# A change to a kernel

A Trainium2 kernel in raw Bass. Each change is traced through the code before it is run; then its result is given, and at the end why.

## The inputs

The reference program's inputs, by name, type and shape:

~~~text
L0_attn_a_x: float32 [8, 512, 128]
L0_attn_a_W_in: float32 [128, 128]
L0_attn_a_Kx: float32 [64, 1, 3]
L0_attn_a_Kz: float32 [64, 1, 3]
L0_attn_a_W_xproj: float32 [24, 64]
L0_attn_a_W_dt: float32 [64, 8]
L0_attn_a_b_dt: float32 [64]
L0_attn_a_A_log: float32 [64, 8]
L0_attn_a_D: float32 [64]
L0_attn_a_W_out: float32 [128, 128]
L0_attn_b_Wq: float32 [128, 128]
L0_attn_b_bq: float32 [128]
L0_attn_b_Wk: float32 [128, 128]
L0_attn_b_bk: float32 [128]
L0_attn_b_Wv: float32 [128, 128]
L0_attn_b_bv: float32 [128]
L0_attn_b_Wo: float32 [128, 128]
L0_attn_b_bo: float32 [128]
L0_ffn_w_router: float32 [128, 8]
L0_ffn_w_gating: float32 [128, 8]
L0_ffn_w_gate: float32 [8, 128, 512]
L0_ffn_w_up: float32 [8, 128, 512]
L0_ffn_w_down: float32 [8, 512, 128]
~~~

## The kernel

This version passes the check below. Parts that the changes do not touch are left out, as marked.

~~~python
import contextlib
import numpy as np
import concourse.bass as bass
from concourse import mybir
from concourse.alu_op_type import AluOpType as ALU
F32 = mybir.dt.float32
F32R = mybir.dt.float32r
ACT = mybir.ActivationFunctionType
AX = mybir.AxisListType.X
B, L, D = 8, 512, 128
P = 128
TT = L // P
INNER, DSTATE, DTRANK = 64, 8, 8
KT = INNER * DSTATE // P
HEADS, HD = 16, 8
CHUNK, LEFT = 10, 25
QT = 100
NQT = -(-L // QT)
KW = QT + LEFT + 1
E, F = 8, 512
NCH = E * F // P
CPE = F // P
LAG = 4
EPS = 1e-5
NEG = -1e30
ORDER = [(0, 1), (1, 1), (2, 1)] + [p for b in range(3, B) for p in ((b - 3, 2), (b, 1))] + [(b, 2) for b in (5, 6, 7)]
MAIN_OF = {p: m for m, p in enumerate(ORDER)}
NM = len(ORDER)
NC = NCH * NM
SETUP = 36
NXB = 4
NH, NU_R = 6, 3
T_HEAD = [-10.5, 18] + [NCH * m - 16 for m in range(2, NM)]
T_FIN = [NCH * (m + 1) + 5 for m in range(NM)]
def _ssm_slots(i):
    if i == 0:
        return dict(ln=-32, win=-31, dt=-27, k=(-25.5, -22.5, -19.5, -16.5), y=-11.5)
# ... lines 38 to 43 left out
T_SSM = [_ssm_slots(i) for i in range(B)]
T_ATT = [38 + 55 * b for b in range(B)]
ATT_PACE = [2.2] + [3.0] * (B - 2) + [2.2]
_COLS = {}
def _layout():
    at = 0
# ... lines 50 to 58 left out
NPACK = _layout()
NRAW = _COLS["w_in"][0]
def build(nc, x_d, pack_d, wg_d, wu_d, wd_d, out_d):
    ctx = contextlib.ExitStack()
    with ctx:
        def sb(name, shape, dt=F32):
            return ctx.enter_context(nc.sbuf_tensor(name, shape, dt))
        def sem(name):
            s = ctx.enter_context(nc.semaphore(name))
            sems.append(s)
            return s
        sems = []
        pack = sb("pack", [P, NPACK - NRAW])
        def pk(name):
            at, n = _COLS[name]
            return pack[:, at - NRAW:at - NRAW + n] if at >= NRAW else raw[:, at:at + n]
        wg = [sb(f"w_gate_{v}", [P, NCH, P], F32R) for v in ("hi", "lo")]
        wu = [sb(f"w_up_{v}", [P, NCH, P], F32R) for v in ("hi", "lo")]
        wd = sb("w_down", [P, NCH, P])
# ... lines 78 to 81 left out
        wdt = [sb(f"w_dt_{v}", [P, P], F32R) for v in ("hi", "lo")]
        neg_a = sb("neg_a", [P, KT])
        half = sb("half", [P, TT])
        xb = [sb(f"x{i}", [P, TT, D]) for i in range(NXB)]
        ffn_out = sb("ffn_out", [P, L])
        fx = [sb(f"ffn_x{s}", [P, L]) for s in range(2)]
        fxh = [sb(f"ffn_x_hi{s}", [P, L], F32R) for s in range(2)]
        fxl = [sb(f"ffn_x_lo{s}", [P, L], F32R) for s in range(2)]
        mixT = [sb(f"mix_t{s}", [E, L]) for s in range(2)]
        mix_b = sb("mix_rows", [P, 2, L])
        h_b = sb("h", [P, NH, L])
        u_b = sb("u", [P, NU_R, L])
        xe = sb("xe", [P, L])
        xeh = sb("xe_hi", [P, 2, L], F32R)
        xel = sb("xe_lo", [P, 2, L], F32R)
        ln_buf = {k: (sb(f"bn6_{k}", [P, TT, 6]), sb(f"mv_{k}", [P, TT, 2]), sb(f"rstd_{k}", [P, TT]))
                  for k in ("ssm_ln", "att_ln", "ffn_ln")}
        lg = sb("route", [P, TT, 2, E])
        lmax = sb("route_max", [P, TT, 2])
        cw = sb("mix", [P, TT, E])
        cws = sb("mix_sums", [P, TT, 4])
        arena = sb("arena", [P, 8, L])
        xb2, zb, delta, tot, cv, sxT = (arena[:, i, :] for i in range(6))
        btile, ctile = arena[:, 6, :], arena[:, 7, :]
        bc_t = sb("bc_rows", [2 * DSTATE, L])
        x_raw = arena[:, 3, :].rearrange("p (t d) -> p t d", t=TT)
        dec = arena[:, 4:6, :]
        xn_ssm = arena[:, 0, :].rearrange("p (t d) -> p t d", t=TT)
        raw = arena[:, :, :].rearrange("p a b -> p (a b)")[:, 6 * L:6 * L + NRAW]
        xs = sb("xs_lo", [P, L], F32R)[:, :]
        xsm = arena[:, 2, :].bitcast(F32R)
        NU = 8 * KW
        N_V, N_S = NQT * HEADS * 9, max(2 * NU, 4 * L)
        with contextlib.ExitStack() as shared:
            qk_s = shared.enter_context(nc.sbuf_tensor("qk_parts", [P, 2, 2, L], F32R))
# ... lines 117 to 127 left out
        XW = L + 2
        with contextlib.ExitStack() as shared:
            ax = shared.enter_context(nc.sbuf_tensor("attn_x", [P, 2, XW], F32R))
# ... lines 131 to 135 left out
        pg = [ctx.enter_context(nc.psum_tensor(f"pg{i}", [P, L], F32)) for i in range(2)]
        pu = [ctx.enter_context(nc.psum_tensor(f"pu{i}", [P, L], F32)) for i in range(2)]
        pd = ctx.enter_context(nc.psum_tensor("pd", [P, L], F32))
        att_ps = [ctx.enter_context(nc.psum_tensor(f"att_ps{i}", [P, L], F32)) for i in range(2)]
        side_ps = [ctx.enter_context(nc.psum_tensor("side_ps", [P, L], F32))]
# ... lines 141 to 144 left out
        pads_set, bias_full = sem("pads_set"), sem("bias_full")
        g_full, u_full, gate_done, h_done = sem("g_full"), sem("u_full"), sem("gate_done"), sem("h_done")
        gated, u_done = sem("gated"), sem("u_done")
        down_done, ffn_ready = sem("down_done"), sem("ffn_ready")
        xe_done, xeh_done, xel_done = sem("xe_done"), sem("xeh_done"), sem("xel_done")
        mix_moved = [sem("mix_moved0"), sem("mix_moved1")]
        att_full, att_free = ([sem(f"att_{v}{i}") for i in range(2)] for v in ("full", "free"))
        side_full, side_free = [sem("side_full")], [sem("side_free")]
        ln_sems = {k: (sem(f"{k}_stats"), sem(f"{k}_rstd"), sem(f"{k}_rows")) for k in ("ssm_ln", "att_ln", "ffn_ln")}
        fx_hi, fx_f32, route_exp, mix_ready = sem("fx_hi"), sem("fx_f32"), sem("route_exp"), sem("mix_ready")
        silu_x, xs_m, xs_done = sem("silu_x"), sem("xs_m"), sem("xs_done")
        dt_soft, delta_done = sem("dt_soft"), sem("delta_done")
        bx_done, dec_exp, scan_done = sem("bx_done"), sem("dec_exp"), sem("scan_done")
        y_part, y_done, b_moved, c_moved = sem("y_part"), sem("y_done"), sem("b_moved"), sem("c_moved")
# ... lines 159 to 167 left out
            def wait(self):
                self.eng.wait_ge(self.s, self.n)
# ... lines 170 to 175 left out
            def at(self, name):
                u, n = self.n[name], len(self.banks)
                return u % n, u // n + 1
            def take(self, pe, name):
                u = self.n[name] = len(self.n)
                i, turn = self.at(name)
                if turn > 1:
                    pe.wait_ge(self.freed[i], turn - 1)
                return self.banks[i]
            def ps(self, name):
                return self.banks[self.at(name)[0]]
            def fill(self, ins, name):
                ins.then_inc(self.full[self.at(name)[0]], 1)
            def wait(self, eng, name):
                i, turn = self.at(name)
                eng.wait_ge(self.full[i], turn)
            def free(self, ins, name):
                ins.then_inc(self.freed[self.at(name)[0]], 1)
            def wait_free(self, eng, name):
                i, turn = self.at(name)
                eng.wait_ge(self.freed[i], turn)
# ... lines 197 to 202 left out
        def tok(rows_d, i):
            return rows_d[i].rearrange("(t p) d -> p t d", p=P)
        def rows(x):
            return x[:, :, :].rearrange("p t d -> p (t d)")
        ident = pk("ident")
        xn_head = ffn_out[:, :].rearrange("p (t d) -> p t d", t=TT)
        def norm_dve(dve, link, kind, k, x, xn):
            stats, rstd_done, out = ln_sems[kind]
            bn6, mv, rstd = ln_buf[kind]
            for t in range(TT):
                link.count(nc.vector.bn_stats(bn6[:, t, :], x[:, t, :]))
            link.wait()
            for t in range(TT):
                nc.vector.bn_aggr(mv[:, t, :], bn6[:, t, :]).then_inc(stats, 1)
            yield
            dve.wait_ge(rstd_done, k + 1)
            for t in range(TT):
                nc.vector.tensor_scalar(xn[:, t, :], x[:, t, :], mv[:, t, 0:1], rstd[:, t:t + 1],
                                        ALU.subtract, ALU.mult).then_inc(out, 1)
        def norm_pool(pool, link, kind, k):
# ... lines 223 to 226 left out
            nc.gpsimd.tensor_tensor(rstd[:, :], rstd[:, :], half[:, :], ALU.pow).then_inc(rstd_done, 1)
        def norm_pe(pe, b, kind, k, name, xn):
            ps = b.take(pe, name)
            pe.wait_ge(ln_sems[kind][2], TT * (k + 1))
            for t in range(TT):
                last = nc.tensor.transpose(ps[:, t * P:(t + 1) * P], xn[:, t, :], ident)
            b.fill(last, name)
        class Finish:
            @staticmethod
            def pe(pe, link, m):
                yield T_FIN[m]
                ps = b.take(pe, ("fin", m))
                pe.wait_ge(ffn_ready, m + 1)
                for t in range(TT):
                    last = nc.tensor.transpose(ps[:, t * P:(t + 1) * P], ffn_out[:, t * P:(t + 1) * P], ident)
                b.fill(last, ("fin", m))
            @staticmethod
            def dve(dve, link, m):
                yield T_FIN[m] + 1
                x = rows(xb[ORDER[m][0] % NXB])
                b.wait(dve, ("fin", m))
                b.free(nc.vector.tensor_tensor(x, b.ps(("fin", m))[:, :], x, ALU.add), ("fin", m))
                b.wait_free(dve, ("fin", m))
        class Head:
            @staticmethod
            def pe(pe, link, m):
                t0, slot = T_HEAD[m], m % 2
                yield t0 + 2.5
                norm_pe(pe, b, "ffn_ln", m, ("ln2", m), xn_head)
                yield t0 + 4.5
                name = ("route", m)
                ps = b.take(pe, name)
                pe.wait_ge(fx_f32, m + 1)
                for t in range(TT):
                    last = nc.tensor.matmul(ps[:, t * 2 * E:(t + 1) * 2 * E], fx[slot][:, t * P:(t + 1) * P],
                                            pk("w_route"), start=True, stop=True)
                b.fill(last, name)
                yield t0 + 8.5
                name = ("mixT", m)
                ps = b.take(pe, name)
                pe.wait_ge(mix_ready, m + 1)
                for t in range(TT):
                    last = nc.tensor.transpose(ps[0:E, t * P:(t + 1) * P], cw[:, t, :], ident)
                b.fill(last, name)
            @staticmethod
            def act(act, link, m):
                t0, slot = T_HEAD[m], m % 2
                yield t0 + 3
                b.wait(act, ("ln2", m))
                ps = b.ps(("ln2", m))
                nc.scalar.copy(fx[slot][:, :], ps[:, :]).then_inc(fx_f32, 1)
                nc.scalar.copy(fxh[slot][:, :], ps[:, :]).then_inc(fx_hi, 1)
                yield t0 + 6
                b.wait_free(act, ("route", m))
                nc.scalar.activation(lg[:, :, 0, :], lg[:, :, 0, :], ACT.Exp).then_inc(route_exp, 1)
                nc.scalar.activation(lg[:, :, 1, :], lg[:, :, 1, :], ACT.Exp, scale=10.0).then_inc(route_exp, 1)
                yield t0 + 9
                b.wait(act, ("mixT", m))
                b.free(nc.scalar.copy(mixT[slot][:, :], b.ps(("mixT", m))[0:E, :]), ("mixT", m))
            @staticmethod
            def dve(dve, link, m):
                t0, slot = T_HEAD[m], m % 2
                yield t0
                for _ in norm_dve(dve, link, "ffn_ln", m, xb[ORDER[m][0] % NXB], xn_head):
                    yield t0 + 1.5
                yield t0 + 3.5
                dve.wait_ge(fx_hi, m + 1)
                b.free(nc.vector.tensor_tensor(fxl[slot][:, :], b.ps(("ln2", m))[:, :],
                                               fxh[slot][:, :].bitcast(F32), ALU.subtract), ("ln2", m))
                yield t0 + 5
                name = ("route", m)
                b.wait(dve, name)
                lps = b.ps(name)[:, 0:TT * 2 * E].rearrange("p (t k e) -> p t k e", t=TT, k=2)
                link(nc.vector.reduce_max(lmax[:, :, :], lps, AX))
                b.free(nc.vector.tensor_tensor(lg[:, :, :, :], lps,
                                               lmax[:, :, :].unsqueeze(3).broadcast_to([P, TT, 2, E]), ALU.subtract), name)
                yield t0 + 7
                dve.wait_ge(route_exp, 2 * (m + 1))
                link.count(nc.vector.reduce_sum(cws[:, :, 0:2], lg[:, :, :, :], AX))
                link(nc.vector.tensor_tensor(cw[:, :, :], lg[:, :, 0, :], lg[:, :, 1, :], ALU.mult))
                link.count(nc.vector.tensor_tensor(cws[:, :, 2], cws[:, :, 0], cws[:, :, 1], ALU.mult))
                link(nc.vector.reduce_sum(cws[:, :, 3], cw[:, :, :], AX))
                link(nc.vector.scalar_tensor_tensor(cws[:, :, 2], cws[:, :, 2], 1e-9, cws[:, :, 3], ALU.mult, ALU.add))
                link(nc.vector.reciprocal(cws[:, :, 2], cws[:, :, 2]))
                nc.vector.tensor_tensor(cw[:, :, :], cw[:, :, :], cws[:, :, 2].unsqueeze(2).broadcast_to([P, TT, E]),
                                        ALU.mult).then_inc(mix_ready, 1)
            @staticmethod
            def pool(pool, link, m):
                yield T_HEAD[m]
                norm_pool(pool, link, "ffn_ln", m)
        class Ssm:
            @staticmethod
            def pe(pe, link, i):
                at = T_SSM[i]
                yield at["ln"]
                norm_pe(pe, b, "ssm_ln", i, ("ln1", i), xn_ssm)
                yield at["win"]
                ps = b.take(pe, ("win", i))
                b.wait_free(pe, ("ln1", i))
                b.fill(nc.tensor.matmul(ps[:, :], pk("w_in"), sxT, start=True, stop=True), ("win", i))
                yield at["dt"]
                pe.wait_ge(xs_done, i + 1)
                ps = b.take(pe, ("dt", i))
                for v in range(2):
                    last = nc.tensor.matmul(ps[:, :], wdt[v][:, :], xs, start=v == 0, stop=v == 1)
                b.fill(last, ("dt", i))
                ps = b.take(pe, ("bc", i))
                for v in range(2):
                    last = nc.tensor.matmul(ps[0:2 * DSTATE, :], wbc[v][:, :], xs, start=v == 0, stop=v == 1)
                b.fill(last, ("bc", i))
                yield at["y"]
                ps = b.take(pe, ("y", i))
                pe.wait_ge(y_done, KT * (i + 1))
                for t in range(TT):
                    out = ps[:, t * P:(t + 1) * P]
                    nc.tensor.matmul(out, tot[:, t * P:(t + 1) * P], pk("w_out_y"), start=True, stop=False)
                    last = nc.tensor.matmul(out, zb[0:INNER, t * P:(t + 1) * P], pk("w_out_z")[0:INNER, :],
                                            start=False, stop=True)
                b.fill(last, ("y", i))
# ... lines 346 to 363 left out
                b.free(nc.scalar.activation(bc_t[:, :], b.ps(("bc", i))[0:2 * DSTATE, :], ACT.Tanh,
                                            scale=pk("bc_sign")[0:2 * DSTATE, :]), ("bc", i))
# ... lines 366 to 373 left out
            def dve(dve, link, i):
# ... lines 375 to 414 left out
                b.wait(dve, ("y", i))
                dve.wait_ge(res_loaded[i % NXB], 16 * (i // NXB + 1))
                b.free(nc.vector.tensor_tensor(x, b.ps(("y", i))[:, :], x, ALU.add), ("y", i))
                b.wait_free(dve, ("y", i))
            @staticmethod
            def sp(sp, link, i):
                at = T_SSM[i]
                for k in range(KT):
                    yield at["k"][k]
                    if k == 0:
                        b.wait_free(sp, ("bc", i))
                    if KT * i + k:
                        sp.wait_ge(scan_done, KT * i + k)
                    sp.dma_start(btile, bc_t[2 * k:2 * k + 2, :].unsqueeze(1).broadcast_to([2, INNER, L])).then_inc(b_moved, 16)
                    yield at["k"][k] + 2
                    if KT * i + k:
                        sp.wait_ge(y_done, KT * i + k)
                    sp.dma_start(ctile, bc_t[DSTATE + 2 * k:DSTATE + 2 * k + 2, :].unsqueeze(1)
                                 .broadcast_to([2, INNER, L])).then_inc(c_moved, 16)
            @staticmethod
            def pool(pool, link, i):
                at = T_SSM[i]
                yield at["ln"] - 2
                norm_pool(pool, link, "ssm_ln", i)
                for k in range(KT):
                    yield at["k"][k] + 1.5
                    pool.wait_ge(b_moved, 16 * (KT * i + k + 1))
                    nc.gpsimd.tensor_tensor(btile, btile, xb2, ALU.mult).then_inc(bx_done, 1)
                    yield at["k"][k] + 3.5
                    pool.wait_ge(c_moved, 16 * (KT * i + k + 1))
                    pool.wait_ge(scan_done, KT * i + k + 1)
                    nc.gpsimd.tensor_tensor(ctile, ctile, dec[:, k % 2, :], ALU.mult).then_inc(y_part, 1)
        UNITS = [(i, p) for i in range(NQT) for p in range(2)]
        NUNIT = len(UNITS)
# ... lines 449 to 452 left out
        class Att:
            @staticmethod
            def at(j, n):
                return T_ATT[j] + 9.5 + n * ATT_PACE[j]
# ... lines 457 to 569 left out
            def dve(dve, link, j):
                at, t0 = (lambda n: Att.at(j, n)), T_ATT[j]
                x = xb[j % NXB]
                yield t0
                for _ in norm_dve(dve, link, "att_ln", j, x, xn_att):
                    yield t0 + 2
                yield t0 + 5
                dve.wait_ge(x_hi, j + 1)
# ... lines 578 to 652 left out
            def pool(pool, link, j):
                x = xb[j % NXB]
                yield T_ATT[j]
                norm_pool(pool, link, "att_ln", j)
                yield T_ATT[j] + 9
                pool.wait_ge(ln_sems["att_ln"][2], TT * (j + 1))
                nc.gpsimd.tensor_tensor(x[:, :, :], x[:, :, :], pk("b_o").unsqueeze(1).broadcast_to([P, TT, D]),
                                        ALU.add).then_inc(x2_bias, 1)
                for n in range(NUNIT):
                    i, p = UNITS[n]
                    nq, nk, _, _ = size(i)
                    yield Att.at(j, n + 2 / 3)
                    pool.wait_ge(s_max, NUNIT * j + n + 1)
                    for rr in range(2):
                        u = s_u[n % 2][0:nq, rr, :, 0:nk]
                        ins = nc.gpsimd.tensor_tensor(u, u, smax[0:nq, rr, :].unsqueeze(2).broadcast_to([nq, 4, nk]),
                                                      ALU.subtract)
                        if rr == 0:
                            link(ins)
                        else:
                            ins.then_inc(s_sub, 1)
        def load_x(sp, link, i):
            yield T_SSM[i]["ln"] - 3
            if i:
                b.wait(sp, ("y", i - 1))
            sp.dma_start(x_raw[:, :, :], tok(x_d, i)).then_inc(raw_loaded, 16)
            if i < NXB:
                sp.dma_start(xb[i][:, :, :], tok(x_d, i)).then_inc(res_loaded[i], 16)
        def store(sp, link, i):
            yield T_FIN[MAIN_OF[i, 2]] + 1.5
            b.wait_free(sp, ("fin", MAIN_OF[i, 2]))
            sp.dma_start(tok(out_d, i), xb[i % NXB][:, :, :]).then_inc(stored, 16)
            if i + NXB < B:
                yield T_FIN[MAIN_OF[i, 2]] + 3
                sp.wait_ge(stored, 16 * (i + 1))
                sp.dma_start(xb[i % NXB][:, :, :], tok(x_d, i + NXB)).then_inc(res_loaded[i % NXB], 16)
        def w_part(j, v):
            return (wg, wu)[j // E][v][:, CPE * (j % E):CPE * (j % E + 1), :].rearrange("p a b -> p (a b)")
        def interleave(jobs, eng, link, step):
            streams = []
            for program, k in jobs:
                gen = program(eng, link, k)
                streams.append([next(gen), gen])
            def run(c):
                while streams:
                    first = min(streams, key=lambda s: s[0])
                    if first[0] > c:
                        return
                    slot = next(first[1], None)
                    if slot is None:
                        streams.remove(first)
                    else:
                        first[0] = max(first[0], slot)
            for c in range(-SETUP, NC + LAG + 1):
                for _ in step(c) or ():
                    run(c)
                run(c + 0.5)
            run(10 ** 6)
        with nc.Block() as block:
            @block.tensor
            def _(pe):
                def chunk(c):
                    if c < 0:
                        return
                    if c == 0:
                        pe.wait_ge(w_lo, 2 * E)
                        pe.wait_ge(wd_loaded, 16 * E)
                        pe.wait_ge(pads_set, 4)
                    if c < NC:
                        m = c // NCH
                        if c % NCH == 0:
                            b.wait_free(pe, ("ln2", m))
                        if c >= 2:
                            pe.wait_ge(gated, c - 1)
                        split3(pg[c % 2][:, :], [w[:, c % NCH, :] for w in wg],
                               (fxh[m % 2][:, :], fxl[m % 2][:, :])).then_inc(g_full, 1)
                    d = c - 1
                    if 0 <= d < NC:
                        e = d // CPE
                        if d >= 2:
                            pe.wait_ge(u_done, d - 1)
                        if d % CPE == 0:
                            pe.wait_ge(xel_done, e + 1)
                        split3(pu[d % 2][:, :], [w[:, d % NCH, :] for w in wu],
                               (xeh[:, e % 2, :], xel[:, e % 2, :])).then_inc(u_full, 1)
                    yield
                    d = c - LAG
                    if 0 <= d < NC:
                        if d % NCH == 0 and d:
                            pe.wait_ge(ffn_ready, d // NCH)
                        pe.wait_ge(h_done, d + 1)
                        nc.tensor.matmul(pd[:, :], wd[:, d % NCH, :], h_b[:, d % NH, :], start=d % NCH == 0,
                                         stop=d % NCH == NCH - 1).then_inc(down_done, 1)
                pe.wait_ge(packed, 32)
                nc.tensor.matmul(pg[0][:, 0:P], pk("w_dtx")[0:DTRANK, :], pk("w_dt")[0:DTRANK, :],
                                 start=True, stop=True).then_inc(wdt_full, 1)
                nc.tensor.matmul(pg[1][:, 0:P], pk("b_v").broadcast_to([P, P]), pk("w_o"),
                                 start=True, stop=True).then_inc(bias_full, 1)
                pe.wait_ge(w_small, 1)
                interleave([(Finish.pe, m) for m in range(NM)] + [(Ssm.pe, i) for i in range(B)]
                           + [(Att.pe, j) for j in range(B)] + [(Head.pe, m) for m in range(NM)], pe, None, chunk)
            @block.sync
            def _(sp):
                sp.dma_start(raw, pack_d[:, 0:NRAW]).then_inc(packed, 16)
                sp.dma_start(pack[:, :], pack_d[:, NRAW:NPACK]).then_inc(packed, 16)
                def spread(e):
                    m = e // E
                    if e % E == 0:
                        b.wait_free(sp, ("mixT", m))
                    if e >= 2:
                        sp.wait_ge(xe_done, e - 1)
                    sp.dma_start(mix_b[:, e % 2, :], mixT[m % 2][e % E:e % E + 1, :].unsqueeze(1)
                                 .broadcast_to([1, P, L])).then_inc(mix_moved[e % 2], 16)
                def chunk(c):
                    j = c + SETUP
                    if 0 <= j < 2 * E:
                        if j >= 3:
                            sp.wait_ge(w_lo, j - 2)
                        sp.dma_start(h_b[:, j % 3, :], (wg_d, wu_d)[j // E][j % E]).then_inc(w_loaded[j % 3], 16)
                    elif j < 3 * E:
                        e = j - 2 * E
                        sp.dma_start(wd[:, CPE * e:CPE * (e + 1), :],
                                     wd_d[e].rearrange("(c p) h -> p c h", p=P)).then_inc(wd_loaded, 16)
                    if c == -1:
                        spread(0)
                    if c >= -1 and (c + 5) % CPE == 0 and c + 5 < NC:
                        spread((c + 5) // CPE)
                interleave([(load_x, i) for i in range(B)] + [(store, i) for i in range(B)] + [(Ssm.sp, i) for i in range(B)]
                           + [(Att.sp, j) for j in range(B)], sp, None, chunk)
                sp.wait_ge(stored, 16 * B)
            @block.scalar
            def _(act):
                link = Chain(act, act_step)
                def expert_hi(e):
                    act.wait_ge(xe_done, e + 1)
                    if e >= 2:
                        act.wait_ge(u_full, CPE * (e - 1))
                    nc.scalar.copy(xeh[:, e % 2, :], xe[:, :]).then_inc(xeh_done, 1)
                def out_of(m):
                    act.wait_ge(down_done, NCH * (m + 1))
                    if m:
                        b.wait(act, ("fin", m - 1))
                    nc.scalar.mul(ffn_out[:, :], pd[:, :], 0.5).then_inc(ffn_ready, 1)
                def split_w(j):
                    act.wait_ge(w_loaded[j % 3], 16 * (j // 3 + 1))
                    nc.scalar.copy(w_part(j, 0), h_b[:, j % 3, :]).then_inc(w_hi, 1)
                def chunk(c):
                    if c < 0:
                        if c + SETUP < 2 * E:
                            split_w(c + SETUP)
                        return
                    if (c - LAG) % NCH == 0 and c >= NCH:
                        out_of(c // NCH - 1)
                    if c < NC:
                        act.wait_ge(g_full, c + 1)
                        if c == 0:
                            act.wait_ge(w_lo, 2 * E)
                        if c >= NH:
                            act.wait_ge(down_done, c - NH + 1)
                        nc.scalar.activation(h_b[:, c % NH, :], pg[c % 2][:, :], ACT.Tanh,
                                             scale=0.5).then_inc(gate_done, 1)
                        if c == 0:
                            expert_hi(0)
                        if c % CPE == 3 and c + 1 < NC:
                            expert_hi(c // CPE + 1)
                    d = c - 1
                    if 0 <= d < NC:
                        act.wait_ge(u_full, d + 1)
                        if d >= NU_R:
                            act.wait_ge(h_done, d - NU_R + 1)
                        nc.scalar.copy(u_b[:, d % NU_R, :], pu[d % 2][:, :]).then_inc(u_done, 1)
                    yield
                act.wait_ge(w_prep, 1)
# ... lines 826 to 829 left out
            @block.vector
            def _(dve):
                link = Chain(dve, dve_step)
                def expert_in(e):
                    dve.wait_ge(mix_moved[e % 2], 16 * (e // 2 + 1))
                    if e >= 1:
                        dve.wait_ge(xel_done, e)
                    nc.vector.tensor_tensor(xe[:, :], mix_b[:, e % 2, :], fx[e // E % 2][:, :], ALU.mult).then_inc(xe_done, 1)
                def split_w(j):
                    dve.wait_ge(w_hi, j + 1)
                    nc.vector.tensor_tensor(w_part(j, 1), h_b[:, j % 3, :], w_part(j, 0).bitcast(F32),
                                            ALU.subtract).then_inc(w_lo, 1)
                def chunk(c):
                    if c < 0:
                        if c + SETUP < 2 * E:
                            split_w(c + SETUP)
                        return
                    if c == 0:
                        expert_in(0)
                    if c % CPE == 3 and c + 1 < NC:
                        expert_in(c // CPE + 1)
                    d = c - 1
                    if 0 <= d < NC:
                        h = h_b[:, d % NH, :]
                        dve.wait_ge(gate_done, d + 1)
                        nc.vector.scalar_tensor_tensor(h, h, 1.0, pg[d % 2][:, :], ALU.add,
                                                       ALU.mult).then_inc(gated, 1)
                    yield
                def small_weights():
                    def both(dst, src):
                        link(nc.vector.tensor_copy(dst[0], src))
                        link(nc.vector.tensor_tensor(dst[1], src, dst[0].bitcast(F32), ALU.subtract))
                    mv = ln_buf["ssm_ln"][1]
                    dve.wait_ge(packed, 32)
                    link(nc.vector.tensor_scalar(mv[:, 0:TT, 0], pk("a_log"), -1.0, None, ALU.mult))
                    nc.vector.tensor_tensor(neg_a[:, :], mv[:, 0:TT, 0], pk("a_log"), ALU.max).then_inc(w_prep, 1)
                    both([w[:, :] for w in wq], pk("w_q"))
                    both([w[:, :] for w in wk], pk("w_k"))
                    both([w[:, :] for w in wv], pk("w_v"))
                    both([w[:, :] for w in wbc], pk("w_bc"))
                    dve.wait_ge(wdt_full, 1)
                    link(nc.vector.tensor_copy(xe[:, 0:P], pg[0][:, 0:P]))
                    both([w[:, :] for w in wdt], xe[:, 0:P])
                    dve.wait_ge(bias_full, 1)
                    link(nc.vector.tensor_tensor(pk("b_o"), pg[1][:, 0:P], pk("b_o"), ALU.add))
                    dve.wait_ge(w_prep, 2)
                    link(nc.vector.scalar_tensor_tensor(neg_a[:, :], pk("a_log"), 0.0, neg_a[:, :], ALU.max, ALU.add))
                    nc.vector.tensor_scalar(neg_a[:, :], neg_a[:, :], -1.0, -1e-4, ALU.mult, ALU.add).then_inc(w_small, 1)
                    dve.wait_ge(w_small, 1)
                small_weights()
                interleave([(Finish.dve, m) for m in range(NM)] + [(Ssm.dve, i) for i in range(B)]
                           + [(Att.dve, j) for j in range(B)] + [(Head.dve, m) for m in range(NM)], dve, link, chunk)
            @block.gpsimd
            def _(pool):
                link = Chain(pool, pool_step)
                def expert_lo(e):
                    pool.wait_ge(xeh_done, e + 1)
                    nc.gpsimd.tensor_tensor(xel[:, e % 2, :], xe[:, :], xeh[:, e % 2, :].bitcast(F32),
                                            ALU.subtract).then_inc(xel_done, 1)
                def chunk(c):
                    if c < 0:
                        return
                    if c == 0:
                        expert_lo(0)
                    if c % CPE == 3 and c + 1 < NC:
                        expert_lo(c // CPE + 1)
                    d = c - 2
                    if 0 <= d < NC:
                        h = h_b[:, d % NH, :]
                        pool.wait_ge(gated, d + 1)
                        pool.wait_ge(u_done, d + 1)
                        nc.gpsimd.tensor_tensor(h, h, u_b[:, d % NU_R, :], ALU.mult).then_inc(h_done, 1)
                    yield
                nc.gpsimd.memset(half[:, :], -0.5).then_inc(pads_set, 1)
                for buf in (axh[:, L:XW], axl[:, L:XW], k3[:, :, L:XW]):
                    nc.gpsimd.memset(buf.bitcast(F32), 0.0).then_inc(pads_set, 1)
                pool.wait_ge(pads_set, 4)
                interleave([(Ssm.pool, i) for i in range(B)] + [(Att.pool, j) for j in range(B)]
                           + [(Head.pool, m) for m in range(NM)], pool, link, chunk)
# ... lines 909 to 915 left out
        at, n = _COLS[name]
# ... lines 917 to 948 left out
def kernel(**inputs):
# ... lines 950 to 955 left out
    aps = [nc.dram_tensor("in_" + n, a.shape, F32, kind="ExternalInput").ap() for n, a in arrays.items()]
    out = nc.dram_tensor("out", (B, L, D), F32, kind="ExternalOutput").ap()
# ... lines 958 to 961 left out
~~~

## The check

Each version is built for the chip and then run in the instruction-level simulator with its race detector on. The run must end, and the outputs must be finite and agree with the reference within bounds. A version can fail by a data race, a semaphore race, a deadlock, NaN or inf, wrong values, a read of memory that it has not written, or a refusal by the build. The simulator fills memory that was never written with NaN and refuses most reads of bytes that still belong to an earlier tile.

## Change 1, to the kernel above

~~~diff
--- before.py
+++ after.py
@@ -29,9 +29,9 @@
 NC = NCH * NM
 SETUP = 36
 NXB = 4
-NH, NU_R = 6, 3
-T_HEAD = [-10.5, 18] + [NCH * m - 16 for m in range(2, NM)]
-T_FIN = [NCH * (m + 1) + 5 for m in range(NM)]
+NH, NU_R = 8, 3
+T_HEAD = [-5.5, 20] + [NCH * m - 9 for m in range(2, NM)]
+T_END = [NCH * (m + 1) + LAG + 1.5 for m in range(NM)]
 def _ssm_slots(i):
     if i == 0:
         return dict(ln=-32, win=-31, dt=-27, k=(-25.5, -22.5, -19.5, -16.5), y=-11.5)
@@ -83,27 +83,23 @@
         neg_a = sb("neg_a", [P, KT])
         half = sb("half", [P, TT])
         xb = [sb(f"x{i}", [P, TT, D]) for i in range(NXB)]
-        ffn_out = sb("ffn_out", [P, L])
+        xn_ffn = sb("ffn_rows", [P, TT, D])
         fx = [sb(f"ffn_x{s}", [P, L]) for s in range(2)]
         fxh = [sb(f"ffn_x_hi{s}", [P, L], F32R) for s in range(2)]
         fxl = [sb(f"ffn_x_lo{s}", [P, L], F32R) for s in range(2)]
-        mixT = [sb(f"mix_t{s}", [E, L]) for s in range(2)]
-        mix_b = sb("mix_rows", [P, 2, L])
         h_b = sb("h", [P, NH, L])
         u_b = sb("u", [P, NU_R, L])
-        xe = sb("xe", [P, L])
-        xeh = sb("xe_hi", [P, 2, L], F32R)
-        xel = sb("xe_lo", [P, 2, L], F32R)
         ln_buf = {k: (sb(f"bn6_{k}", [P, TT, 6]), sb(f"mv_{k}", [P, TT, 2]), sb(f"rstd_{k}", [P, TT]))
                   for k in ("ssm_ln", "att_ln", "ffn_ln")}
         lg = sb("route", [P, TT, 2, E])
         lmax = sb("route_max", [P, TT, 2])
-        cw = sb("mix", [P, TT, E])
+        mix = [sb(f"mix{s}", [P, TT, E]) for s in range(2)]
         cws = sb("mix_sums", [P, TT, 4])
         arena = sb("arena", [P, 8, L])
         xb2, zb, delta, tot, cv, sxT = (arena[:, i, :] for i in range(6))
         btile, ctile = arena[:, 6, :], arena[:, 7, :]
         bc_t = sb("bc_rows", [2 * DSTATE, L])
+        bc_d = [nc.dram_tensor(f"bc_spread{s}", (2 * DSTATE, L), F32, kind="Internal").ap() for s in range(2)]
         x_raw = arena[:, 3, :].rearrange("p (t d) -> p t d", t=TT)
         dec = arena[:, 4:6, :]
         xn_ssm = arena[:, 0, :].rearrange("p (t d) -> p t d", t=TT)
@@ -145,13 +141,12 @@
         pads_set, bias_full = sem("pads_set"), sem("bias_full")
         g_full, u_full, gate_done, h_done = sem("g_full"), sem("u_full"), sem("gate_done"), sem("h_done")
         gated, u_done = sem("gated"), sem("u_done")
-        down_done, ffn_ready = sem("down_done"), sem("ffn_ready")
-        xe_done, xeh_done, xel_done = sem("xe_done"), sem("xeh_done"), sem("xel_done")
-        mix_moved = [sem("mix_moved0"), sem("mix_moved1")]
+        down_done, summed = sem("down_done"), sem("summed")
         att_full, att_free = ([sem(f"att_{v}{i}") for i in range(2)] for v in ("full", "free"))
         side_full, side_free = [sem("side_full")], [sem("side_free")]
         ln_sems = {k: (sem(f"{k}_stats"), sem(f"{k}_rstd"), sem(f"{k}_rows")) for k in ("ssm_ln", "att_ln", "ffn_ln")}
         fx_hi, fx_f32, route_exp, mix_ready = sem("fx_hi"), sem("fx_f32"), sem("route_exp"), sem("mix_ready")
+        bc_out = sem("bc_out")
         silu_x, xs_m, xs_done = sem("silu_x"), sem("xs_m"), sem("xs_done")
         dt_soft, delta_done = sem("dt_soft"), sem("delta_done")
         bx_done, dec_exp, scan_done = sem("bx_done"), sem("dec_exp"), sem("scan_done")
@@ -205,7 +200,6 @@
         def rows(x):
             return x[:, :, :].rearrange("p t d -> p (t d)")
         ident = pk("ident")
-        xn_head = ffn_out[:, :].rearrange("p (t d) -> p t d", t=TT)
         def norm_dve(dve, link, kind, k, x, xn):
             stats, rstd_done, out = ln_sems[kind]
             bn6, mv, rstd = ln_buf[kind]
@@ -231,28 +225,12 @@
             for t in range(TT):
                 last = nc.tensor.transpose(ps[:, t * P:(t + 1) * P], xn[:, t, :], ident)
             b.fill(last, name)
-        class Finish:
-            @staticmethod
-            def pe(pe, link, m):
-                yield T_FIN[m]
-                ps = b.take(pe, ("fin", m))
-                pe.wait_ge(ffn_ready, m + 1)
-                for t in range(TT):
-                    last = nc.tensor.transpose(ps[:, t * P:(t + 1) * P], ffn_out[:, t * P:(t + 1) * P], ident)
-                b.fill(last, ("fin", m))
-            @staticmethod
-            def dve(dve, link, m):
-                yield T_FIN[m] + 1
-                x = rows(xb[ORDER[m][0] % NXB])
-                b.wait(dve, ("fin", m))
-                b.free(nc.vector.tensor_tensor(x, b.ps(("fin", m))[:, :], x, ALU.add), ("fin", m))
-                b.wait_free(dve, ("fin", m))
         class Head:
             @staticmethod
             def pe(pe, link, m):
                 t0, slot = T_HEAD[m], m % 2
                 yield t0 + 2.5
-                norm_pe(pe, b, "ffn_ln", m, ("ln2", m), xn_head)
+                norm_pe(pe, b, "ffn_ln", m, ("ln2", m), xn_ffn)
                 yield t0 + 4.5
                 name = ("route", m)
                 ps = b.take(pe, name)
@@ -260,13 +238,6 @@
                 for t in range(TT):
                     last = nc.tensor.matmul(ps[:, t * 2 * E:(t + 1) * 2 * E], fx[slot][:, t * P:(t + 1) * P],
                                             pk("w_route"), start=True, stop=True)
-                b.fill(last, name)
-                yield t0 + 8.5
-                name = ("mixT", m)
-                ps = b.take(pe, name)
-                pe.wait_ge(mix_ready, m + 1)
-                for t in range(TT):
-                    last = nc.tensor.transpose(ps[0:E, t * P:(t + 1) * P], cw[:, t, :], ident)
                 b.fill(last, name)
             @staticmethod
             def act(act, link, m):
@@ -280,14 +251,12 @@
                 b.wait_free(act, ("route", m))
                 nc.scalar.activation(lg[:, :, 0, :], lg[:, :, 0, :], ACT.Exp).then_inc(route_exp, 1)
                 nc.scalar.activation(lg[:, :, 1, :], lg[:, :, 1, :], ACT.Exp, scale=10.0).then_inc(route_exp, 1)
-                yield t0 + 9
-                b.wait(act, ("mixT", m))
-                b.free(nc.scalar.copy(mixT[slot][:, :], b.ps(("mixT", m))[0:E, :]), ("mixT", m))
             @staticmethod
             def dve(dve, link, m):
                 t0, slot = T_HEAD[m], m % 2
+                cw = mix[slot]
                 yield t0
-                for _ in norm_dve(dve, link, "ffn_ln", m, xb[ORDER[m][0] % NXB], xn_head):
+                for _ in norm_dve(dve, link, "ffn_ln", m, xb[ORDER[m][0] % NXB], xn_ffn):
                     yield t0 + 1.5
                 yield t0 + 3.5
                 dve.wait_ge(fx_hi, m + 1)
@@ -308,8 +277,9 @@
                 link(nc.vector.reduce_sum(cws[:, :, 3], cw[:, :, :], AX))
                 link(nc.vector.scalar_tensor_tensor(cws[:, :, 2], cws[:, :, 2], 1e-9, cws[:, :, 3], ALU.mult, ALU.add))
                 link(nc.vector.reciprocal(cws[:, :, 2], cws[:, :, 2]))
-                nc.vector.tensor_tensor(cw[:, :, :], cw[:, :, :], cws[:, :, 2].unsqueeze(2).broadcast_to([P, TT, E]),
-                                        ALU.mult).then_inc(mix_ready, 1)
+                nc.vector.scalar_tensor_tensor(cw[:, :, :], cw[:, :, :], 0.5,
+                                               cws[:, :, 2].unsqueeze(2).broadcast_to([P, TT, E]),
+                                               ALU.mult, ALU.mult).then_inc(mix_ready, 1)
             @staticmethod
             def pool(pool, link, m):
                 yield T_HEAD[m]
@@ -419,17 +389,21 @@
             @staticmethod
             def sp(sp, link, i):
                 at = T_SSM[i]
+                bc_r = bc_d[i % 2]
+                yield at["dt"] + 1
+                b.wait_free(sp, ("bc", i))
+                sp.dma_start(bc_r, bc_t[:, :]).then_inc(bc_out, 16)
                 for k in range(KT):
                     yield at["k"][k]
                     if k == 0:
-                        b.wait_free(sp, ("bc", i))
+                        sp.wait_ge(bc_out, 16 * (i + 1))
                     if KT * i + k:
                         sp.wait_ge(scan_done, KT * i + k)
-                    sp.dma_start(btile, bc_t[2 * k:2 * k + 2, :].unsqueeze(1).broadcast_to([2, INNER, L])).then_inc(b_moved, 16)
+                    sp.dma_start(btile, bc_r[2 * k:2 * k + 2, :].unsqueeze(1).broadcast_to([2, INNER, L])).then_inc(b_moved, 16)
                     yield at["k"][k] + 2
                     if KT * i + k:
                         sp.wait_ge(y_done, KT * i + k)
-                    sp.dma_start(ctile, bc_t[DSTATE + 2 * k:DSTATE + 2 * k + 2, :].unsqueeze(1)
+                    sp.dma_start(ctile, bc_r[DSTATE + 2 * k:DSTATE + 2 * k + 2, :].unsqueeze(1)
                                  .broadcast_to([2, INNER, L])).then_inc(c_moved, 16)
             @staticmethod
             def pool(pool, link, i):
@@ -571,6 +545,7 @@
                 at, t0 = (lambda n: Att.at(j, n)), T_ATT[j]
                 x = xb[j % NXB]
                 yield t0
+                dve.wait_ge(summed, E * TT * (MAIN_OF[j, 1] + 1))
                 for _ in norm_dve(dve, link, "att_ln", j, x, xn_att):
                     yield t0 + 2
                 yield t0 + 5
@@ -679,11 +654,11 @@
             if i < NXB:
                 sp.dma_start(xb[i][:, :, :], tok(x_d, i)).then_inc(res_loaded[i], 16)
         def store(sp, link, i):
-            yield T_FIN[MAIN_OF[i, 2]] + 1.5
-            b.wait_free(sp, ("fin", MAIN_OF[i, 2]))
+            yield T_END[MAIN_OF[i, 2]]
+            sp.wait_ge(summed, E * TT * (MAIN_OF[i, 2] + 1))
             sp.dma_start(tok(out_d, i), xb[i % NXB][:, :, :]).then_inc(stored, 16)
             if i + NXB < B:
-                yield T_FIN[MAIN_OF[i, 2]] + 3
+                yield T_END[MAIN_OF[i, 2]] + 1.5
                 sp.wait_ge(stored, 16 * (i + 1))
                 sp.dma_start(xb[i % NXB][:, :, :], tok(x_d, i + NXB)).then_inc(res_loaded[i % NXB], 16)
         def w_part(j, v):
@@ -703,11 +678,14 @@
                         streams.remove(first)
                     else:
                         first[0] = max(first[0], slot)
-            for c in range(-SETUP, NC + LAG + 1):
+            for c in range(-SETUP, NC + LAG + 3):
                 for _ in step(c) or ():
                     run(c)
                 run(c + 0.5)
             run(10 ** 6)
+        def downs(c):
+            d = c - LAG
+            return [x for x in ((d - 1, d), (d,), (d,), ())[(d - 1) % CPE] if 0 <= x < NC]
         with nc.Block() as block:
             @block.tensor
             def _(pe):
@@ -721,6 +699,7 @@
                     if c < NC:
                         m = c // NCH
                         if c % NCH == 0:
+                            pe.wait_ge(fx_hi, m + 1)
                             b.wait_free(pe, ("ln2", m))
                         if c >= 2:
                             pe.wait_ge(gated, c - 1)
@@ -728,41 +707,32 @@
                                (fxh[m % 2][:, :], fxl[m % 2][:, :])).then_inc(g_full, 1)
                     d = c - 1
                     if 0 <= d < NC:
-                        e = d // CPE
+                        m = d // NCH
                         if d >= 2:
                             pe.wait_ge(u_done, d - 1)
-                        if d % CPE == 0:
-                            pe.wait_ge(xel_done, e + 1)
                         split3(pu[d % 2][:, :], [w[:, d % NCH, :] for w in wu],
-                               (xeh[:, e % 2, :], xel[:, e % 2, :])).then_inc(u_full, 1)
+                               (fxh[m % 2][:, :], fxl[m % 2][:, :])).then_inc(u_full, 1)
                     yield
-                    d = c - LAG
-                    if 0 <= d < NC:
-                        if d % NCH == 0 and d:
-                            pe.wait_ge(ffn_ready, d // NCH)
+                    for d in downs(c):
                         pe.wait_ge(h_done, d + 1)
-                        nc.tensor.matmul(pd[:, :], wd[:, d % NCH, :], h_b[:, d % NH, :], start=d % NCH == 0,
-                                         stop=d % NCH == NCH - 1).then_inc(down_done, 1)
+                        if d % CPE == 0 and d:
+                            pe.wait_ge(summed, TT * (d // CPE))
+                        for t in range(TT):
+                            last = nc.tensor.matmul(pd[:, t * P:(t + 1) * P], h_b[:, d % NH, t * P:(t + 1) * P],
+                                                    wd[:, d % NCH, :], start=d % CPE == 0 and t == 0,
+                                                    stop=d % CPE == CPE - 1 and t == TT - 1)
+                        last.then_inc(down_done, 1)
                 pe.wait_ge(packed, 32)
                 nc.tensor.matmul(pg[0][:, 0:P], pk("w_dtx")[0:DTRANK, :], pk("w_dt")[0:DTRANK, :],
                                  start=True, stop=True).then_inc(wdt_full, 1)
                 nc.tensor.matmul(pg[1][:, 0:P], pk("b_v").broadcast_to([P, P]), pk("w_o"),
                                  start=True, stop=True).then_inc(bias_full, 1)
                 pe.wait_ge(w_small, 1)
-                interleave([(Finish.pe, m) for m in range(NM)] + [(Ssm.pe, i) for i in range(B)]
-                           + [(Att.pe, j) for j in range(B)] + [(Head.pe, m) for m in range(NM)], pe, None, chunk)
+                interleave([(Ssm.pe, i) for i in range(B)] + [(Att.pe, j) for j in range(B)] + [(Head.pe, m) for m in range(NM)], pe, None, chunk)
             @block.sync
             def _(sp):
                 sp.dma_start(raw, pack_d[:, 0:NRAW]).then_inc(packed, 16)
                 sp.dma_start(pack[:, :], pack_d[:, NRAW:NPACK]).then_inc(packed, 16)
-                def spread(e):
-                    m = e // E
-                    if e % E == 0:
-                        b.wait_free(sp, ("mixT", m))
-                    if e >= 2:
-                        sp.wait_ge(xe_done, e - 1)
-                    sp.dma_start(mix_b[:, e % 2, :], mixT[m % 2][e % E:e % E + 1, :].unsqueeze(1)
-                                 .broadcast_to([1, P, L])).then_inc(mix_moved[e % 2], 16)
                 def chunk(c):
                     j = c + SETUP
                     if 0 <= j < 2 * E:
@@ -773,26 +743,12 @@
                         e = j - 2 * E
                         sp.dma_start(wd[:, CPE * e:CPE * (e + 1), :],
                                      wd_d[e].rearrange("(c p) h -> p c h", p=P)).then_inc(wd_loaded, 16)
-                    if c == -1:
-                        spread(0)
-                    if c >= -1 and (c + 5) % CPE == 0 and c + 5 < NC:
-                        spread((c + 5) // CPE)
                 interleave([(load_x, i) for i in range(B)] + [(store, i) for i in range(B)] + [(Ssm.sp, i) for i in range(B)]
                            + [(Att.sp, j) for j in range(B)], sp, None, chunk)
                 sp.wait_ge(stored, 16 * B)
             @block.scalar
             def _(act):
                 link = Chain(act, act_step)
-                def expert_hi(e):
-                    act.wait_ge(xe_done, e + 1)
-                    if e >= 2:
-                        act.wait_ge(u_full, CPE * (e - 1))
-                    nc.scalar.copy(xeh[:, e % 2, :], xe[:, :]).then_inc(xeh_done, 1)
-                def out_of(m):
-                    act.wait_ge(down_done, NCH * (m + 1))
-                    if m:
-                        b.wait(act, ("fin", m - 1))
-                    nc.scalar.mul(ffn_out[:, :], pd[:, :], 0.5).then_inc(ffn_ready, 1)
                 def split_w(j):
                     act.wait_ge(w_loaded[j % 3], 16 * (j // 3 + 1))
                     nc.scalar.copy(w_part(j, 0), h_b[:, j % 3, :]).then_inc(w_hi, 1)
@@ -801,8 +757,6 @@
                         if c + SETUP < 2 * E:
                             split_w(c + SETUP)
                         return
-                    if (c - LAG) % NCH == 0 and c >= NCH:
-                        out_of(c // NCH - 1)
                     if c < NC:
                         act.wait_ge(g_full, c + 1)
                         if c == 0:
@@ -811,10 +765,6 @@
                             act.wait_ge(down_done, c - NH + 1)
                         nc.scalar.activation(h_b[:, c % NH, :], pg[c % 2][:, :], ACT.Tanh,
                                              scale=0.5).then_inc(gate_done, 1)
-                        if c == 0:
-                            expert_hi(0)
-                        if c % CPE == 3 and c + 1 < NC:
-                            expert_hi(c // CPE + 1)
                     d = c - 1
                     if 0 <= d < NC:
                         act.wait_ge(u_full, d + 1)
@@ -830,11 +780,18 @@
             @block.vector
             def _(dve):
                 link = Chain(dve, dve_step)
-                def expert_in(e):
-                    dve.wait_ge(mix_moved[e % 2], 16 * (e // 2 + 1))
-                    if e >= 1:
-                        dve.wait_ge(xel_done, e)
-                    nc.vector.tensor_tensor(xe[:, :], mix_b[:, e % 2, :], fx[e // E % 2][:, :], ALU.mult).then_inc(xe_done, 1)
+                def weigh(e):
+                    m = e // E
+                    x = xb[ORDER[m][0] % NXB]
+                    if e % E == 0:
+                        dve.wait_ge(mix_ready, m + 1)
+                    dve.wait_ge(down_done, CPE * (e + 1))
+                    for t in range(TT):
+                        if e:
+                            dve.wait_ge(summed, TT * (e - 1) + t + 1)
+                        nc.vector.scalar_tensor_tensor(x[:, t, :], pd[:, t * P:(t + 1) * P],
+                                                       mix[m % 2][:, t, e % E:e % E + 1], x[:, t, :],
+                                                       ALU.mult, ALU.add).then_inc(summed, 1)
                 def split_w(j):
                     dve.wait_ge(w_hi, j + 1)
                     nc.vector.tensor_tensor(w_part(j, 1), h_b[:, j % 3, :], w_part(j, 0).bitcast(F32),
@@ -844,16 +801,15 @@
                         if c + SETUP < 2 * E:
                             split_w(c + SETUP)
                         return
-                    if c == 0:
-                        expert_in(0)
-                    if c % CPE == 3 and c + 1 < NC:
-                        expert_in(c // CPE + 1)
                     d = c - 1
                     if 0 <= d < NC:
                         h = h_b[:, d % NH, :]
                         dve.wait_ge(gate_done, d + 1)
                         nc.vector.scalar_tensor_tensor(h, h, 1.0, pg[d % 2][:, :], ALU.add,
                                                        ALU.mult).then_inc(gated, 1)
+                    d = c - 1 - LAG
+                    if d >= 0 and d % CPE == CPE - 1:
+                        weigh(d // CPE)
                     yield
                 def small_weights():
                     def both(dst, src):
@@ -868,8 +824,8 @@
                     both([w[:, :] for w in wv], pk("w_v"))
                     both([w[:, :] for w in wbc], pk("w_bc"))
                     dve.wait_ge(wdt_full, 1)
-                    link(nc.vector.tensor_copy(xe[:, 0:P], pg[0][:, 0:P]))
-                    both([w[:, :] for w in wdt], xe[:, 0:P])
+                    link(nc.vector.tensor_copy(u_b[:, 0, 0:P], pg[0][:, 0:P]))
+                    both([w[:, :] for w in wdt], u_b[:, 0, 0:P])
                     dve.wait_ge(bias_full, 1)
                     link(nc.vector.tensor_tensor(pk("b_o"), pg[1][:, 0:P], pk("b_o"), ALU.add))
                     dve.wait_ge(w_prep, 2)
@@ -877,22 +833,13 @@
                     nc.vector.tensor_scalar(neg_a[:, :], neg_a[:, :], -1.0, -1e-4, ALU.mult, ALU.add).then_inc(w_small, 1)
                     dve.wait_ge(w_small, 1)
                 small_weights()
-                interleave([(Finish.dve, m) for m in range(NM)] + [(Ssm.dve, i) for i in range(B)]
-                           + [(Att.dve, j) for j in range(B)] + [(Head.dve, m) for m in range(NM)], dve, link, chunk)
+                interleave([(Ssm.dve, i) for i in range(B)] + [(Att.dve, j) for j in range(B)] + [(Head.dve, m) for m in range(NM)], dve, link, chunk)
             @block.gpsimd
             def _(pool):
                 link = Chain(pool, pool_step)
-                def expert_lo(e):
-                    pool.wait_ge(xeh_done, e + 1)
-                    nc.gpsimd.tensor_tensor(xel[:, e % 2, :], xe[:, :], xeh[:, e % 2, :].bitcast(F32),
-                                            ALU.subtract).then_inc(xel_done, 1)
                 def chunk(c):
                     if c < 0:
                         return
-                    if c == 0:
-                        expert_lo(0)
-                    if c % CPE == 3 and c + 1 < NC:
-                        expert_lo(c // CPE + 1)
                     d = c - 2
                     if 0 <= d < NC:
                         h = h_b[:, d % NH, :]
~~~

### Trace

1. The hunks in order.
- Constants: NH 6 to 8, T_HEAD moved, T_FIN replaced by T_END.
- Buffers: `ffn_out`, `mixT`, `mix_b`, `xe`, `xeh` and `xel` go. `xn_ffn`, two `mix` slots and two Internal DRAM tensors `bc_d` come.
- Semaphores: `ffn_ready`, the `xe*` set and `mix_moved` go. `summed` and `bc_out` come.
- `Finish` and the mixT part of `Head` go, and the mix weight takes a factor 0.5.
- `Ssm.sp` copies `bc_t` to DRAM, then broadcasts from there.
- `Att.dve` and `store` wait on `summed`.
- The loop range grows by two, and `downs` is added.
- PE: up-projections read `fxh`/`fxl`, and down-projections use `h_b` as stationary, four matmuls into column blocks of `pd`.
- SP, ACT and Pool lose the expert helpers.
- DVE gains `weigh`, and `u_b[:, 0, 0:P]` is the setup scratch.

2. Is the arithmetic kept? The old code multiplied the up input by the mix row and scaled the total by 0.5. The up product is linear in its input, so a per-token weight may be applied after the down product. `weigh` uses `mix[m % 2][:, t, e % E:e % E + 1]`, a [P,1] scalar holding 0.5 times the weight. The matmul output is `h_b` block transposed times `wd`: partitions are tokens t*128+p, columns are D. `x[:, t, :]` has that layout, as `tok` shows. The values agree.

3. Does `downs` visit every d once, in order? NCH=32, CPE=4, NM=16, NC=512.
- c=4: d=0, index 3, nothing.
- c=5: d=1, index 0, gives 0 and 1. c=6 gives 2, c=7 gives 3, c=8 nothing, c=9 gives 4 and 5.
- c=513 gives 508 and 509; c=515 gives 511. c=517 proposes 512 and 513, both filtered.

All 512 appear once. The range ends at c=518. `weigh` runs at c=8 for e=0 and at c=516 (d=511) for e=127; c=517 and 518 give remainders 0 and 1. Complete.

4. Does one start flag clear enough? Only `d % CPE == 0 and t == 0` starts. The Trainium skill's PSUM page says such a matmul clears the bits of the whole 2 KiB bank over the quadrants it writes. M=128 covers all four quadrants. Blocks t=1..3 of the first d find clear bits and overwrite; d+1..d+3 add. `pd` is exactly one bank and has no other user shown. No partial sum is cut, because the next start comes only with the next expert.

5. Can PE overwrite `pd` while DVE reads it? Expert 1 starts at d=4 behind `pe.wait_ge(summed, TT * (d // CPE))`, value 4, all four additions of expert 0. DVE reads behind `dve.wait_ge(down_done, CPE * (e + 1))`, value 4. At d=508 the wait is 508, additions through e=126. Both directions are held, so there is no bank collision either.

6. Can those waits lock? PE reaches d=3 in chunk 7, DVE weighs in chunk 8, PE needs it in chunk 9. ACT at c=8 waits `down_done` 1, met by chunk 5. At c=12 it waits 5 (d=4), issued in PE chunk 9. PE's g chunk 9 needs `gated` 8, from DVE chunk 8, which needs `gate_done` 8 from ACT chunk 7. The cycle has slack. The eight-slot h ring frees slot c%8 at `down_done >= c - 7`, exactly d=c-8.

7. Is the repeated update of x ordered on DVE? Expert e, block t waits `TT * (e - 1) + t + 1`. For e=1, t=0 it is 1, the write of e=0, t=0; for e=127, t=3 it is 508. Each read-after-write has its own wait. Operands: only `pd` is PSUM, x and mix are SBUF, x starts at partition 0 and the output is fp32. That is legal for VectorE.

8. Who reads the finished x? `Att.dve` waits 32*(MAIN_OF+1) before `bn_stats`. Is that wait ahead of its own increments in the DVE stream? j=0: weigh ends at c=36, attention at 38. j=3 (m=4): 164 against 203. j=6 (m=10): 356 against 368. j=7 (m=12): 420 against 423. All increments precede. The Pool bias addition waits for attention rows, hence after it. `store` waits `summed` before its DMA, and the reload waits `stored`.

9. Do fx buffers survive the longer use? Main m reads `fxh`/`fxl` until up d=32m+31 at chunk 32(m+1). Head m+2 transposes at 32(m+2)-6.5 on PE, for m=0 at 57.5 against 32. ACT and DVE rewrite only after that transpose's full semaphore, and the TensorE page states that matmuls complete in order. At c%32==0 PE waits both `fx_hi` and the ln2 free, so hi and lo are written. Closed.

10. Does `xn_ffn` or `mix` get overwritten early? Head m+1 writes `xn_ffn` after DVE waited `fx_hi` m+1, which follows the PE transposes. `mix[m % 2]` is ready at about 32m-2 and first used at 32m+8; for m=0, 1.5 against 8; for m=1, 27 against 40. Head m+2 rewrites it near 32m+62, after the last weigh at 32m+36, whose `summed` values DVE has since waited on.

11. Is the DRAM detour ordered? The copy waits for the tanh through the bc free. The first broadcast waits `bc_out` 16*(i+1), a full count, as the DMA page demands. Slot i%2 is rewritten at i+2: `load_x` for i+2 follows `b.wait(sp, ("y", i + 1))`, which follows all `y_done`, hence all `c_moved` for i. Source shape [2,64,512] into [128,512] keeps the earlier shape. The ACT waits protecting `bc_t` are left out; any of them on a later broadcast also covers `bc_out`, because SP waits it first.

12. Setup scratch: `u_b` slot 0 is read by DVE before `w_small`; PE waits `w_small`, and ACT writes it only after `u_full` 1. `h_b` weight staging uses slots 0..2; ACT waits `w_lo` 16 at c=0. Space falls: 20 KiB per partition removed, about 6.1 KiB added.

13. Bank ring: the removed `fin` and `mixT` takes go with their waits and frees. Head 0 takes ln2 at -3 and DVE frees at -2; route is taken at -1 and freed at -0.5; exps at 0.5 precede DVE's wait at 1.5. `_ssm_slots` is left out for i>0, so the shifted heads' meeting with those takes is not fully checkable. PE waiting on DVE one slot ahead does not close a cycle, since DVE chunk c needs only PE chunk c-1.

14. No step ends in a fault. The riskiest new access is the down matmul restarting `pd` while DVE adds the former expert; `pe.wait_ge(summed, TT * (d // CPE))` closes it. The remaining doubt is the shifted schedule against unseen slots. The forecast is a pass.

Verdict before the run: it passes the check (chance of passing: 84 in 100).

### Result

The version passed the check. It also gave the right result on a Trainium2 chip.

## Why change 1 passed

A near version failed with a data race:

~~~text
PsumBankConflict: PSUM bank conflict (core 0): DVE READ(pd) and the earlier PE WRITE(pd) both use PSUM bank 4, partitions 0-31, and nothing orders them: the earlier instruction is PE instruction #97 and engine DVE is only synchronized with PE instructions through #94.
Prior Instruction I-189 :  PE Matmult out=[dt.float32@pd_set+384:[[512, 128], [1, 128]]] in=[dt.float32@w_down_set+384:[[4096, 128], [1, 128]], dt.float32@h_set+1920:[[3072, 128], [1, 128]]] start_tensor_calc=False stop_tensor_calc=True tile_size=(128, 128) tile_position=(0, 0)  update:S[down_done]++1
[cut]
~~~

From that version to this one (the hunks that bear on the fault; 3 others are left out):

~~~diff
--- before.py
+++ after.py
@@ -711,13 +714,13 @@
                                (fxh[m % 2][:, :], fxl[m % 2][:, :])).then_inc(u_full, 1)
                     yield
-                    d = c - LAG
-                    if 0 <= d < NC:
+                    for d in downs(c):
                         pe.wait_ge(h_done, d + 1)
+                        if d % CPE == 0 and d:
+                            pe.wait_ge(summed, TT * (d // CPE))
                         for t in range(TT):
-                            if d % CPE == 0 and d:
-                                pe.wait_ge(summed, TT * (d // CPE - 1) + t + 1)
-                            nc.tensor.matmul(pd[:, t * P:(t + 1) * P], h_b[:, d % NH, t * P:(t + 1) * P],
-                                             wd[:, d % NCH, :], start=d % CPE == 0 and t == 0,
-                                             stop=d % CPE == CPE - 1 and t == TT - 1).then_inc(down_done, 1)
+                            last = nc.tensor.matmul(pd[:, t * P:(t + 1) * P], h_b[:, d % NH, t * P:(t + 1) * P],
+                                                    wd[:, d % NCH, :], start=d % CPE == 0 and t == 0,
+                                                    stop=d % CPE == CPE - 1 and t == TT - 1)
+                        last.then_inc(down_done, 1)
                 pe.wait_ge(packed, 32)
                 nc.tensor.matmul(pg[0][:, 0:P], pk("w_dtx")[0:DTRANK, :], pk("w_dt")[0:DTRANK, :],
@@ -783,6 +786,6 @@
                     if e % E == 0:
                         dve.wait_ge(mix_ready, m + 1)
+                    dve.wait_ge(down_done, CPE * (e + 1))
                     for t in range(TT):
-                        dve.wait_ge(down_done, TT * (CPE * (e + 1) - 1) + t + 1)
                         if e:
                             dve.wait_ge(summed, TT * (e - 1) + t + 1)
~~~

The place most easily broken is `pd`, a single PSUM bank holding four token blocks that PE writes and DVE drains. Here `weigh` waits once, `dve.wait_ge(down_done, CPE * (e + 1))`. Only the last matmul of each `d` increments `down_done`, so for e=0 the value 4 means all sixteen matmuls are complete. In the other direction, `pe.wait_ge(summed, TT * (d // CPE))` holds d=4 until all four additions of expert 0 are done.

The near version tracked blocks instead. DVE waited `TT * (CPE * (e + 1) - 1) + t + 1`, which is 13 for e=0, t=0. That value leaves the matmuls of d=3, t=1..3 free to run. The message names a PE write at `pd_set+384` with `h_set+1920` (3*512+384), so d=3, t=3. DVE was synchronized only through #94, against #97; the reader is likely the t=0 addition. The columns are disjoint but the bank is shared. The near PE wait, `TT * (d // CPE - 1) + t + 1`, left the same gap in reverse; no run shows that one.

The rule comes from the message and the Trainium skill's PSUM page: order two engines by bank and quadrant, not by address. This version passed in the simulator and on the chip.

The trace in hindsight. Step 5 decided it: it took both waits on `pd`, values 4 and 4, and 508 for d=508, and drew the absence of a bank collision from them. Step 4 had established that `pd` is exactly one bank. The recount agrees on `downs`, the `summed` values, the attention times and the 20 against about 6.1 KiB. Step 11 rested on left-out ACT waits for `bc_t`, and step 13 on the left-out `_ssm_slots`; the result settles both doubts for this schedule.

To carry over. When an accumulator bank written by PE is drained in column blocks by another engine, check that the waits in both directions cover every access to the whole bank, not just the matching block.
